# A change to a kernel

A Trainium2 kernel in raw Bass. Each change is traced through the code before it is run; then its result is given, and at the end why.

## The inputs

From the reference program:

~~~python
kernel_name = 'mk_vit_tower_d1_tok_img256_03ee64'
~~~

The reference program's inputs, by name, type and shape:

~~~text
x: float32 [4, 256, 56, 56]
L0_tok_w1: float32 [768, 256]
L0_tok_b1: float32 [768]
L0_tok_w2: float32 [256, 256]
L0_tok_b2: float32 [256]
L0_tok_pos_emb: float32 [7, 7]
L0_attn_qkv_w: float32 [256, 768]
L0_attn_qkv_b: float32 [768]
L0_attn_proj_w: float32 [256, 256]
L0_attn_proj_b: float32 [256]
L0_attn_rpb_table: float32 [127, 8]
L0_ffn_attention_mask: float32 [8, 1, 1, 4096]
L0_ffn_wr: float32 [256, 1]
L0_ffn_br: float32 [1]
L0_ffn_w1: float32 [256, 1024]
L0_ffn_b1: float32 [1024]
L0_ffn_w2: float32 [1024, 256]
L0_ffn_b2: float32 [256]
~~~

## The kernel

This version passes the check below. Parts that the changes do not touch are left out, as marked.

~~~python
from contextlib import ExitStack
import concourse.bass as bass
from concourse import mybir
ALU = mybir.AluOpType
ACT = mybir.ActivationFunctionType
AX = mybir.AxisListType
F32 = mybir.dt.float32
I32 = mybir.dt.int32
U32 = mybir.dt.uint32
F32R = mybir.dt.float32r
B = 4
C = 256
# ... lines 13 to 15 left out
NH = 8
DH = C // NH
WS = 4
GROUP = SIDE // 2 * WS
# ... lines 20 to 22 left out
CH = 448
# ... lines 24 to 28 left out
HG = NH // G
FIRST = 64
KT = 1 + (N - FIRST) // 128
SLOTS = 5
# ... lines 33 to 143 left out
def windows_and_qkv(nc, d, first):
    with ExitStack() as ctx:
# ... lines 146 to 162 left out
        prob = [sb(f"prob{i}", [GROUP, NH, GROUP]) for i in range(2)]
# ... lines 164 to 371 left out
        def _(pe):
# ... lines 373 to 402 left out
            def turn(n, half):
# ... lines 404 to 406 left out
                for h in range(NH):
                    mm = nc.tensor.transpose(ps_t[0:GROUP, h // 4, (h % 4) * GROUP:(h % 4 + 1) * GROUP],
                                             prob[half][:, h, :], ident[0:GROUP, 0:GROUP])
# ... lines 410 to 679 left out
        def _(act):
# ... lines 681 to 691 left out
            def exps(n, half):
                k = 2 * n + half
                act.wait_ge(shifted, ONE + k + 1)
                nc.scalar.activation(prob[half][:, :, :], logit[half][:, :, :], ACT.Exp).then_inc(prob_ready, 1)
            def keep_t(n, half):
                k = 2 * n + half
                act.wait_ge(t_ready, ONE + k + 1)
                nc.scalar.activation(probT[half][:, :, :].rearrange("p (a h) k -> p a (h k)", a=2),
                                     ps_t[0:GROUP, :, 0:4 * GROUP], ACT.Copy).then_inc(t_kept, 1)
            def keep_sums(n, half):
                k = 2 * n + half
                act.wait_ge(o_ready, ONE + k + 1)
                act.wait_ge(normalized, ONE + k - half)
                nc.scalar.activation(sums[half][:, :], ps_t[:, 0, 0:2 * CT * GROUP], ACT.Copy).then_inc(o_kept, 1)
            def keep(m, job, bank):
                act.wait_ge(q_ready, ONE + QK * m + job + 1)
                act.wait_ge(lo_ready, ONE + QK * m + job - job % 2)
                nc.scalar.activation(full[job % 2][:, :], bank[:, 0:CH], ACT.Identity, bias=bias_col2[:, job:job + 1],
                                     scale=SCALE if job < CT else 1.0).then_inc(full_ready, 1)
            def norm_rows(m):
                act.wait_ge(off_ready, ONE + m + 1)
                act.wait_ge(xT_ready, ONE + CT * m)
                for r in range(NQ):
                    nc.scalar.activation(xn[:, r, :], h1[:, r, :], ACT.Identity, bias=off[:, r:r + 1],
                                         scale=rstd[:, r:r + 1]).then_inc(xn_ready, 1)
            def keep_xT(m):
                act.wait_ge(v2_ready, ONE + 2 * m)
                for c in range(CT):
                    act.wait_ge(xT_ready, ONE + CT * m + c + 1)
                    nc.scalar.activation(xnT[:, c, :], ps_q[:, c, 0:CH], ACT.Copy).then_inc(xT_kept, 1)
            third = ps_t[:, 1, :]
            bank = [ps_q[:, i, :] for i in range(2)]
            def one(m, units, norm, project, last=False):
                n, before = 2 * m, m - 2
                if project:
                    keep(before, 0, third)
                if units:
                    keep_qk(n + 1, 1, 1, 0)
                    keep_t(n, 0)
                    exps(n, 1)
                    keep_sums(n, 0)
                if project:
                    keep(before, 1, bank[1])
                if units:
                    keep_t(n, 1)
                    if not last:
                        keep_qk(n + 2, 0, 0, 0)
                    keep_sums(n, 1)
                    exps(n + 1, 0)
                    n = n + 1
                if project:
                    keep(before, 2, third)
                if units and not last:
                    keep_qk(n + 1, 0, 1, 1)
                if project:
                    keep(before, 3, bank[0])
                if units:
                    keep_t(n, 0)
                if norm:
                    norm_rows(m - 1)
                if units:
                    exps(n, 1)
                    keep_sums(n, 0)
                    keep_t(n, 1)
                    if not last:
                        keep_qk(n + 2, 1, 0, 1)
                if norm:
                    keep_xT(m - 1)
                if units:
                    keep_sums(n, 1)
                    if not last:
                        exps(n + 1, 0)
            keep_qk(FIRST_UNIT, 0, 0, 0)
            keep_qk(FIRST_UNIT, 0, 1, 1)
            keep_qk(1, 1, 0, 1)
            exps(0, 0)
            rounds(act, one)
PHASES = B * G
GROUP_BLOCKS = [range(-(-7 * s // 2), -(-7 * (s + 1) // 2)) for s in range(PER_IMAGE)]
TILE_BLOCK = [7 * s // 2 for s in range(PER_IMAGE)]
# ... lines 772 to 778 stand in the diff
        entries += [("max", s, r, j, c) for r in blocks[:MORE] for j in range(HG) for c in range(PER_IMAGE)]
        for p in range(2):
            entries += [("max", s, r, j, c) for r in blocks[MORE:] for j in (2 * p, 2 * p + 1) for c in range(PER_IMAGE)]
            entries.append(("turn", s, p))
    for e in [e for e in entries if e[0] == "turn"]:
        at = entries.index(e)
        entries.remove(e)
        entries.insert(min(len(entries), at + TURN_AFTER), e)
    maxes, need = 0, [MAX_EACH * (blocks[-1] + 1) + spill for blocks, spill in zip(GROUP_BLOCKS, SPILLS)]
    need[-1] -= SPILLS[-1]
    for n, e in enumerate(entries):
        maxes += e[0] == "max"
        if maxes == need[len(ends)] and (n + 1 == len(entries) or entries[n + 1][0] == "max"):
            ends.append(n + 1)
    begins = [SPILLS[-1]] + ends[:-1]
    slots = [[(e, 0) for e in range(a, z)] for a, z in zip(begins, ends)]
    slots[-1] += [(e, 1) for e in range(SPILLS[-1])]
    return entries, slots
def full_attention(nc, d, first_phase):
    with ExitStack() as ctx:
        sb = lambda n, s, t=F32: ctx.enter_context(nc.sbuf_tensor(n, s, t))
        ps = lambda n, s: ctx.enter_context(nc.psum_tensor(n, s, F32))
        sems = []
        def sem(name):
            sems.append(ctx.enter_context(nc.semaphore(name)))
            return sems[-1]
        keys = [first_phase.keys, sb("keys1", [STACK + 1, HG, N], F32R)]
        queries = [first_phase.queries, sb("queries1", [STACK + 1, HG, AHEAD], F32R)]
        values = [sb(f"values{u}", [128, KT, HG * DH]) for u in range(2)]
        corner_hi, corner_lo = first_phase.corner_hi, first_phase.corner_lo
        prob = sb("prob3", [128, SLOTS, HG, CH])
        tile_sum = [sb(f"tile_sum{i}", [128, HG, CH]) for i in range(2)]
        ident_r = sb("ident_r", [128, 128], F32R)
        ones = sb("ones3", [128, 2, DH])
        tops = sb("tops", [BLK, HG, 4, PER_IMAGE])
        shift = sb("shift", [BLK, 2, KT, 2])
        shift_rows = [sb(f"shift_rows{p}", [8, BLK], F32R) for p in range(2)]
        den = sb("den3", [128, CH])
        out = [sb(f"out{i}", [128, CH]) for i in range(2)]
        SB = 3
        MB = 3
        ps_s = ps("ps_s3", [128, SB, 512])
        ps_m = ps("ps_m", [128, MB, 512])
        ps_o = ps("ps_o", [128, 512])
        ps_d = ps("ps_d", [128, 512])
        s_ready, exp_done, tile_used, d_used, summed = (
            sem("s_ready3"), sem("exp_done"), sem("tile_used"), sem("d_used"), sem("summed"))
        m_ready, m_used, shift_ready = sem("m_ready"), sem("m_used"), sem("shift_ready")
        id_zero, id_set, idr_set, ones_set, rows_set, tops_set = (
            sem("id_zero3"), sem("id_set3"), sem("idr_set"), sem("ones_set3"), sem("rows_set"), sem("tops_set"))
        k_in = [first_phase.k_in, [sem(f"k_in1_{j}") for j in range(HG)]]
        v_in = [sem(f"v_in{u}") for u in range(2)]
        q_in = [first_phase.q_in, [sem(f"q_in1_{pair}") for pair in range(2)]]
        corner_in, ahead_in = first_phase.corner_in, sem("ahead_in")
        shift_in = [sem(f"shift_in{p}") for p in range(2)]
        o_kept, den_kept, recip_done, out_ready = sem("o_kept3"), sem("den_kept"), sem("recip_done"), sem("out_ready")
        out_out = [sem(f"out_out{u}") for u in range(2)]
        HALVES = PER_IMAGE * PHASES
        TILES = HG * KT
        SUMS = len(SUM_TILES)
        D_ITEMS = SUMS + 1
        BEHIND = SLOTS - 1
        RECIPS = 8
        NORMALIZE_AT = 21
        ROUND = G * PER_IMAGE
        entries, slots = max_entries()
        ENTRIES = len(entries)
        assert ENTRIES % MB == 0
        ADDS = [len(tiles) - 1 for tiles in SUM_TILES]
        ADDS_HALF = sum(ADDS)
        start_counts(nc, sems, {tile_used: BEHIND})
        block = ctx.enter_context(nc.Block())
        class Half:
            def __init__(self, n, k):
                q, r = divmod(k, ROUND)
                self.h = n * ROUND + k
                self.hm = r
                self.s = r % PER_IMAGE
                self.g = r // PER_IMAGE
                self.b = n + q
                self.p = n * G + (G * q + self.g)
                self.u = self.g
                self.v = r % 2
                self.has_before = not (n is FIRST_ROUND and k == 0)
                self.has_next = not (n is FIRST_ROUND and k == HALVES - 1)
        FIRST_ROUND = 0
        def halves(engine, half):
            half(Half(FIRST_ROUND, 0))
            with engine.Fori(0, B - 1) as n:
                for k in range(1, ROUND + 1):
                    half(Half(n, k))
            for k in range((B - 1) * ROUND + 1, B * ROUND):
                half(Half(FIRST_ROUND, k))
        def after(x):
            n = Half(FIRST_ROUND, x.hm + 1)
            n.h = x.h + 1
            wraps = x.s == PER_IMAGE - 1
            n.p = x.p + int(wraps)
            n.b = x.b + int(wraps and x.g == 1)
            return n
        def last_phase(x):
            return isinstance(x.h, int) and x.h >= HALVES - PER_IMAGE
        def score_bank(hm, i):
            return (i + hm) % SB
        def bank_before(hm, i):
            if i >= SB:
                return i - SB + 1
            before = (hm - 1) % ROUND
            return max(k for k in range(TILES) if score_bank(before, k) == score_bank(hm, i)) + 1 - TILES
        def keys_of(t):
            return (0, FIRST) if t == 0 else (FIRST + 128 * (t - 1), 128)
        def entry_of_turn(s, p):
            return entries.index(("turn", s, p))
        def added(t):
            n = 0
            for tiles, adds in zip(SUM_TILES, ADDS):
                if t in tiles:
                    return n + max(1, tiles.index(t))
                n += adds
        @block.sync
        def _(sp):
            def load_keys(x, j):
                for row, part in ((0, 0), (DH, 1), (2 * DH, 0)):
                    sp.dma_start(keys[x.u][row:row + DH, j, :].bitcast(F32),
                                 d.k[x.g, part, j * DH:(j + 1) * DH, bass.ds(x.b * N, N)]).then_inc(k_in[x.u][j], 16)
            def load_values(x):
                cols = slice(x.g * HG * DH, (x.g + 1) * HG * DH)
                sp.dma_start(values[x.u][0:FIRST, 0, :], d.v_rows[x.b, 0:FIRST, cols]).then_inc(v_in[x.u], 16)
                sp.dma_start(values[x.u][:, 1:KT, :],
                             d.v_rows[x.b, FIRST:N, cols].rearrange("(t p) c -> p t c", p=128)).then_inc(v_in[x.u], 16)
            def load_queries(x):
                at = BLK * TILE_BLOCK[x.s]
                w = min(AHEAD, N - at)
                for pair in range(2):
                    rows = slice(2 * pair * DH, 2 * (pair + 1) * DH)
                    for row, part in ((0, 0), (DH, 0), (2 * DH, 1)):
                        sp.dma_start(queries[x.v][row:row + DH, 2 * pair:2 * pair + 2, 0:w].bitcast(F32),
                                     d.q[x.g, part, rows, bass.ds(x.b * N + at, w)].rearrange("(j d) n -> d j n", j=2)
                                     ).then_inc(q_in[x.v][pair], 16)
            def load_ahead(x):
                for row, part in ((0, 0), (DH, 0), (2 * DH, 1)):
                    sp.dma_start(queries[1 - x.v][row:row + DH, :, OWN * BLK:AHEAD].bitcast(F32),
                                 d.q[x.g, part, :, bass.ds(x.b * N, MORE * BLK)].rearrange("(j d) n -> d j n", j=HG)
                                 ).then_inc(ahead_in, 16)
            def load_corner(x):
                sp.dma_start(corner_hi[:, :, :].bitcast(F32), d.corner[x.g, :, 0]).then_inc(corner_in, 16)
                sp.dma_start(corner_lo[:, :, :].bitcast(F32), d.corner[x.g, :, 1]).then_inc(corner_in, 16)
            def shifts(x, p):
                sp.wait_ge(m_used, ONE + ENTRIES * x.p + entry_of_turn(x.s, p) + 1)
                for j in range(2):
                    sp.dma_start(queries[x.v][STACK:STACK + 1, 2 * p + j, 0:OWN * BLK].bitcast(F32),
                                 shift_rows[p][j:8:2, :].bitcast(F32)).then_inc(shift_in[p], 16)
            def store(x):
                sp.wait_ge(out_ready, ONE + x.h + 1)
                sp.dma_start(d.a2[G * PER_IMAGE * x.b + G * x.s + x.g], out[x.v][:, :]).then_inc(out_out[x.v], 16)
            def half(x):
                y = after(x)
                if x.has_next:
                    sp.wait_ge(s_ready, ONE + TILES * x.h)
                    load_queries(y)
                    if y.s == PER_IMAGE - 1 and not last_phase(y):
                        load_ahead(after(y))
                    more = not last_phase(x)
                    if more and x.s < HG:
                        load_keys(phase_after(x), x.s)
                    if more and x.s == 1:
                        load_corner(phase_after(x))
                    if more and x.s == HG:
                        load_values(phase_after(x))
                    shifts(y, 0)
                if x.has_before:
                    store(half_before(x))
                if x.has_next:
                    shifts(y, 1)
            def phase_after(x):
                y = Half(FIRST_ROUND, (x.hm // PER_IMAGE + 1) * PER_IMAGE)
                y.p, y.b = x.p + 1, x.b + x.g
                return y
            def half_before(x):
                y = Half(FIRST_ROUND, (x.hm - 1) % ROUND)
                y.h = x.h - 1
                y.b = x.b - int(x.hm == 0)
                return y
            first = Half(FIRST_ROUND, 0)
            load_values(first)
            for p in range(2):
                shifts(first, p)
            halves(sp, half)
            store(Half(FIRST_ROUND, HALVES - 1))
            for u in range(2):
                sp.wait_ge(out_out[u], ONE + 8 * HALVES)
        @block.gpsimd
        def _(pool):
            nc.gpsimd.memset(out[0][:, 0:128], 0.0).then_inc(id_zero, 1)
            pool.wait_ge(id_zero, ONE + 1)
            nc.gpsimd.affine_select(out=out[0][:, 0:128], in_=out[0][:, 0:128], compare_op=ALU.not_equal, fill=1.0,
                                    base=0, pattern=[[-1, 128]], channel_multiplier=1).then_inc(id_set, 1)
            pool.wait_ge(id_set, ONE + 1)
            nc.gpsimd.tensor_copy(ident_r[:, :], out[0][:, 0:128]).then_inc(idr_set, 1)
            pool.wait_ge(idr_set, ONE + 1)
            nc.gpsimd.memset(ones[:, 1, :], 1.0).then_inc(rows_set, 1)
            for u in range(2):
                pool.wait_ge(rows_set, ONE + u + 1)
                nc.gpsimd.memset(keys[u][STACK:STACK + 1, :, :].bitcast(F32), 1.0).then_inc(rows_set, 1)
            def normalize(h, v):
                pool.wait_ge(recip_done, ONE + RECIPS * (h + 1))
                nc.gpsimd.tensor_tensor(out[v][:, :], out[v][:, :], den[:, :], ALU.mult).then_inc(out_ready, 1)
            def half(x):
                n = 0
                for k, tiles in enumerate(SUM_TILES):
                    if x.has_before or k > 1:
                        pool.wait_ge(d_used, ONE + x.h * D_ITEMS + (k if k > 1 else k - 1))
                    for before, t in zip(tiles, tiles[1:]):
                        pool.wait_ge(exp_done, ONE + x.h * TILES + HG * (t + 1))
                        left = prob[:, before % SLOTS, :, :]
                        if before != tiles[0]:
                            pool.wait_ge(summed, ONE + x.h * ADDS_HALF + n)
                            left = tile_sum[k % 2][:, :, :]
                        nc.gpsimd.tensor_tensor(tile_sum[k % 2][:, :, :], left, prob[:, t % SLOTS, :, :],
                                                ALU.add).then_inc(summed, 1)
                        n += 1
                        if t == NORMALIZE_AT and x.has_before:
                            normalize(x.h - 1, 1 - x.v)
            half(Half(FIRST_ROUND, 0))
            half(Half(FIRST_ROUND, 1))
            with pool.Fori(1, HALVES // 2) as h:
                for v in range(2):
                    x = Half(FIRST_ROUND, 2 + v)
                    x.h = 2 * h + v
                    half(x)
            normalize(HALVES - 1, (HALVES - 1) % 2)
        @block.tensor
        def _(pe):
            pe.wait_ge(idr_set, ONE + 1)
            def score(x, t, j):
                at, k = keys_of(t)
                i = HG * t + j
                if t == 0 and j % 2 == 0:
                    pe.wait_ge(shift_in[j // 2], ONE + 32 * (x.h + 1))
                if x.has_before or i >= SB:
                    pe.wait_ge(exp_done, ONE + x.h * TILES + bank_before(x.hm, i))
                o = ps_s[0:k, score_bank(x.hm, i), :]
                last = t == KT - 1 and x.s == 0
                own = (CH * x.s) % BLK
                mm = nc.tensor.matmul(o[:, 0:CH], keys[x.u][:, j, at:at + k], queries[x.v][:, j, own:own + CH],
                                      start=True, stop=not last, skip_group_check=last)
                if last:
                    for part in (corner_hi, corner_lo):
                        mm = nc.tensor.matmul(o[:, 0:BLK], ident_r[:, :], part[:, j, :],
                                              start=False, stop=part is corner_lo, skip_group_check=True)
                mm.then_inc(s_ready, 1)
            def weigh(x, t):
                pe.wait_ge(exp_done, ONE + x.h * TILES + HG * (t + 1))
                if t == 0:
                    pe.wait_ge(o_kept, ONE + x.h)
                    if x.s == 0:
                        pe.wait_ge(v_in[x.u], ONE + 32 * (x.b + 1))
                for j in range(HG):
                    mm = nc.tensor.matmul(ps_o[j * DH:(j + 1) * DH, 0:CH], values[x.u][:, t, j * DH:(j + 1) * DH],
                                          prob[:, t % SLOTS, j, :], start=(t == 0), stop=(t == KT - 1))
                mm.then_inc(tile_used, 1)
            def total(x, k):
                if k == 0:
                    pe.wait_ge(den_kept, ONE + x.h)
                else:
                    pe.wait_ge(summed, ONE + x.h * ADDS_HALF + sum(ADDS[:k]))
                for j in range(HG):
                    moving = prob[:, 0, j, :] if k == 0 else tile_sum[(k - 1) % 2][:, j, :]
                    mm = nc.tensor.matmul(ps_d[j * DH:(j + 1) * DH, 0:CH], ones[:, int(k > 0), :], moving,
                                          start=(k == 0), stop=(k == SUMS))
                mm.then_inc(d_used, 1)
            def fill(y, e, next_phase):
                kind, group, *what = entries[e]
                p = y.p + next_phase
                if not (isinstance(p, int) and p == 0 and e < MB):
                    pe.wait_ge(m_used, ONE + ENTRIES * p + e - MB + 1)
                if kind == "turn":
                    pair, = what
                    pe.wait_ge(shift_ready, ONE + 2 * PER_IMAGE * p + 2 * group + pair + 1)
                    base = TILE_BLOCK[group]
                    nc.tensor.transpose(ps_m[0:8, e % MB, 0:BLK],
                                        shift[:, pair, base:base + 4, :].rearrange("q b j -> q (b j)"),
                                        ident_r[:, :].bitcast(F32)).then_inc(m_ready, 1)
                    return
                r, j, c = what
                u, v = (y.u + next_phase) % 2, (y.v + group + PER_IMAGE * next_phase - y.s) % 2
                very_first = isinstance(p, int) and p == 0 and group == 0
                ahead = r in GROUP_BLOCKS[group][:MORE] and not very_first
                if group == 0 and r == 0 and c == 0:
                    pe.wait_ge(k_in[u][j], ONE + 48 * (y.b + int(next_phase and y.g == 1) + 1))
                    if j == 0 and not very_first:
                        pe.wait_ge(ahead_in, ONE + 48 * p)
                if j % 2 == 0 and c == 0 and r == (0 if very_first else GROUP_BLOCKS[group][MORE]):
                    pe.wait_ge(q_in[v][j // 2], ONE + 24 * (y.h - y.v) + 48)
                tile = queries[1 - v if ahead else v]
                at = BLK * (OWN + r - GROUP_BLOCKS[group][0] if ahead else r - TILE_BLOCK[group])
                rows = min(BLK, N - BLK * r)
                corner = r == 0 and c == PER_IMAGE - 1
                if corner and j == 0:
                    pe.wait_ge(corner_in, ONE + 32 * (p + 1))
                o = ps_m[0:rows, e % MB, :]
                mm = nc.tensor.matmul(o[:, 0:CH], tile[0:STACK, j, at:at + rows], keys[u][0:STACK, j, c * CH:(c + 1) * CH],
                                      start=True, stop=not corner, skip_group_check=corner)
                if corner:
                    mm = nc.tensor.matmul(o[:, CH - BLK:CH], corner_hi[:, j, :], ident_r[:, :],
                                          start=False, stop=True, skip_group_check=True)
                mm.then_inc(m_ready, 1)
            bursts = {i: [] for i in range(TILES)}
            for t in range(KT):
                i = HG * (t + 1) + 3
                bursts[i % TILES].append((weigh, t, i >= TILES))
            bursts[HG * 4 + 3].append((total, 0, False))
            for k, tiles in enumerate(SUM_TILES):
                i = HG * tiles[-1] + 15
                while not bursts[i % TILES]:
                    i += 1
                bursts[i % TILES].append((total, k + 1, i >= TILES))
            for i in bursts:
                bursts[i].sort(key=lambda item: not item[2])
            def half(x):
                y = after(x)
                slot = [(e, n) for e, n in slots[y.s] if not (n and last_phase(y))] if x.has_next else []
                done = 0
                for i in range(TILES):
                    score(x, i // HG, i % HG)
                    while done < len(slot) and (done + 1) * TILES <= (i + 1) * len(slot):
                        fill(y, *slot[done])
                        done += 1
                    for what, k, of_before in bursts[i]:
                        if not of_before:
                            what(x, k)
                        elif x.has_before:
                            what(before(x), k)
            def before(x):
                y = Half(FIRST_ROUND, (x.hm - 1) % ROUND)
                y.h = x.h - 1
                return y
            for e in range(slots[0][-1][0] + 1):
                fill(Half(FIRST_ROUND, 0), e, 0)
            pe.wait_ge(ones_set, ONE + 5)
            pe.wait_ge(rows_set, ONE + 3)
            halves(pe, half)
            end = Half(FIRST_ROUND, HALVES - 1)
            weigh(end, KT - 1)
            for i in range(TILES):
                for what, k, of_before in bursts[i]:
                    if of_before and what is total:
                        total(end, k)
        @block.scalar
        def _(act):
            def keep_den(h):
# ... lines 1130 to 1132 left out
            def half(x):
                for t in range(KT):
                    at, k = keys_of(t)
                    act.wait_ge(tile_used, ONE + x.h * KT + t)
                    if t > SLOTS:
                        act.wait_ge(summed, ONE + x.h * ADDS_HALF + added(t - SLOTS))
                    elif t == SLOTS:
                        act.wait_ge(d_used, ONE + x.h * D_ITEMS + 1)
                    elif x.has_before:
                        act.wait_ge(summed, ONE + (x.h - 1) * ADDS_HALF + added(t + KT - SLOTS))
                    for j in range(HG):
                        i = HG * t + j
                        act.wait_ge(s_ready, ONE + x.h * TILES + i + 1)
                        nc.scalar.activation(prob[0:k, t % SLOTS, j, :], ps_s[0:k, score_bank(x.hm, i), 0:CH],
# ... lines 1147 to 1152 left out
        def _(dve):
# ... lines 1154 to 1203 left out
            nc.vector.memset(prob[FIRST:128, 0, :, :], 0.0).then_inc(ones_set, 1)
# ... lines 1205 to 1248 left out
def gated_ffn(nc, d):
    with ExitStack() as ctx:
# ... lines 1251 to 1256 left out
        assert 2 * KEPT == N and sum(FFN_TILES) * ROWS == B * KEPT
# ... lines 1258 to 1297 left out
        sized, above, equal, fits, chosen, left, far, moved, slot = (
            sb(n, [QT, TILES]) for n in ("sized", "above", "equal", "fits", "chosen", "left", "far", "moved", "slot"))
# ... lines 1300 to 1338 left out
        def tiles_done(u):
            return sum(FFN_TILES[v] for v in range(u % 2, u + 1, 2))
        @block.sync
        def _(sp):
# ... lines 1343 to 1382 left out
            for i in range(2):
                sp.wait_ge(out_out[i], 16 * sum(FFN_TILES[i::2]))
# ... lines 1385 to 1603 left out
        def _(dve):
# ... lines 1605 to 1666 left out
            def search(b, s):
# ... lines 1668 to 1702 left out
                else:
                    ranks = ps_c[0:QT, in_ranks]
                    then(b, nc.vector.tensor_tensor(left[:, :], local[:, :], ranks, ALU.subtract))
                    then(b, nc.vector.tensor_scalar(left[:, :], left[:, :], float(KEEP), None, ALU.add))
                    then(b, nc.vector.tensor_scalar(far[:, :], left[:, :], float(KEPT), float((B - 1) * KEPT), ALU.is_ge,
                                                    ALU.mult))
                    then(b, nc.vector.tensor_tensor(left[:, :], left[:, :], far[:, :], ALU.add))
                    then(b, nc.vector.tensor_tensor(moved[:, :], ranks, left[:, :], ALU.subtract))
                    then(b, nc.vector.tensor_tensor(moved[:, :], moved[:, :], chosen[:, :], ALU.mult))
                    then(b, nc.vector.tensor_tensor(slot[:, :], left[:, :], moved[:, :], ALU.add))
# ... lines 1713 to 1831 left out
~~~

## The check

Each version is built for the chip and then run in the instruction-level simulator with its race detector on. The run must end, and the outputs must be finite and agree with the reference within bounds. A version can fail by a data race, a semaphore race, a deadlock, NaN or inf, wrong values, a read of memory that it has not written, or a refusal by the build. The simulator fills memory that was never written with NaN and refuses most reads of bytes that still belong to an earlier tile. The race detector takes semaphore waits and drains, with what follows from them, as order. Queue order serves between TensorE's matmuls and transposes, except in the row-tile case below; on another engine it does not order a compute instruction's write after an earlier compute instruction's read, whatever the distance. It also counts as data races, when nothing orders them, two engines on one PSUM bank and 32-partition quadrant, reads included; two matmuls from different row tiles of one tiling mode into one bank and quadrant; and two Pool instructions in which different Q7 cores both read or both write the same 16 partitions, the cores being counted from each operand's start partition. A wait on an engine's compute instruction covers its earlier compute instructions. Most reads of SBUF or PSUM bytes last written under another tensor's name are refused, padding included.

## Change 1, to the kernel above

~~~diff
--- before.py
+++ after.py
@@ -772,7 +772,8 @@
 MAX_EACH = HG * PER_IMAGE
 SPILLS = [8, 24, 12, 28, 16, 32, 20]
 TURN_AFTER = 3
-SUM_TILES = [(1, 2, 3, 4)] + [(t, t + 1, t + 2) for t in range(5, 23, 3)] + [(23, 24)]
+SUM_SIZES = (4, 3, 4, 3, 3, 4, 3)
+SUM_TILES = [tuple(range(1 + sum(SUM_SIZES[:k]), 1 + sum(SUM_SIZES[:k + 1]))) for k in range(len(SUM_SIZES))]
 def max_entries():
     entries, ends = [], []
     for s, blocks in enumerate(GROUP_BLOCKS):
~~~

### Trace

1. The diff has one hunk.
   - `SUM_TILES` becomes a list built from `SUM_SIZES = (4, 3, 4, 3, 3, 4, 3)`.
   - It feeds `SUMS`, `D_ITEMS`, `ADDS`, `ADDS_HALF`, `added`, the Pool adds into `tile_sum[k % 2]`, the PE `total` bursts, and the counts of `summed` and `d_used`.

2. Values. The sizes sum to 24, which gives (1..4), (5..7), (8..11), (12..14), (15..17), (18..21), (22..24). The old list had eight groups ending in (20,21,22), (23,24). With TILES = 100 and KT = 25, tiles 1..24 are each covered once and tile 0 goes through `total(x, 0)`. `SUMS` goes 8 to 7, `D_ITEMS` 9 to 8, `ADDS` is [3,2,3,2,2,3,2], and `ADDS_HALF` goes 16 to 17.

3. Are `prob` slots still released correctly? `added(t)` returns `n + max(1, tiles.index(t))`. Tile 11 gives 5 + 3 = 8, the add that reads it. Tile 22 gives 15 + 1 = 16, the first add of group 6, which reads tiles 22 and 23. For t < 5 in a later half, ACT waits on `added(t + KT - SLOTS)`, tiles 20..24, which occupy slots 0..4. Tile 5 waits on `d_used` h*8 + 1, the reader of tile 0. Closed by `added`.

4. Burst positions. `i = HG * tiles[-1] + 15` gives 31, 43, 59, 71, 83, 99, 111 for totals 1..7. Each index is of the form 4m + 3 and already holds a `weigh`, so the `while` never advances. Only 111 wraps: total 7 runs at i = 11 of the next half. The sort places it ahead of `weigh(x, 1)`.

5. Could the longer groups deadlock? Group 4 (tile 15) on Pool needs `d_used` h*8 + 4, so totals 0..3, the last at i = 59. ACT's tile 20 (i = 80) is the first to need `added(15)`, so PE is past 59. Group 5 needs total 4 at 71 while tile 23 starts at i = 92. Group 6 needs total 5 at 83 while its first dependent exp is i = 108. Total 6 at i = 99 needs tile 21, exps through 87. No cycle appears in the printed lines. `NORMALIZE_AT` = 21 is still a non-first member of (18..21), so `normalize` runs once per half.

6. Is `tile_sum` reuse inside a half protected? Sum k overwrites sum k-2. That sum is read by `total(x, k-1)`, whose completion is count k. Pool waits `x.h * D_ITEMS + k` for k > 1. Closed there.

7. Is reuse across halves protected? The wait is `ONE + x.h * D_ITEMS + (k if k > 1 else k - 1)`. At k = 0 that is h*D_ITEMS - 1.
   - Before: eight sums. The last user of `tile_sum[0]` was sum 6, read by total 7, count 8 = 9 - 1. The wait covered it.
   - Now: seven sums. The last user of `tile_sum[0]` is sum 6 (6 % 2 = 0), read by `total(before, 7)` through `tile_sum[(k - 1) % 2]` = `tile_sum[0]`, count 8 = D_ITEMS. For h = 1 the wait is ONE + 7, which covers totals 0..6 only. Total 6 reads `tile_sum[1]`.
   So the wait falls one short: the next half's first Pool add writes `tile_sum[0]` with no `d_used` order against the PE read.

8. Does another wait close it? The add for (1, 2) waits `exp_done` h*100 + 12, exps 0..11 of the new half. Exp 11 needs `s_ready` of score 11. PE issues score 11, then fills, then `total(before, 7)`, so that chain ends before the read. ACT's tile 2 waits `tile_used` at h*25 + 2; with the initial BEHIND = 4 this covers old weighs up to tile 22, all issued before burst 11. It also waits `summed` for `added(22)`, a Pool count, not a PE read. Pool has no other wait before the add, since `normalize` comes only at t = 21.

9. The hidden ACT lines around `keep_den` could order it only by waiting for total 7 before exp 11. Score 11 itself waits for exps through 8 (`bank_before` = 9), so such a wait would have to sit exactly between exps 9 and 11. No printed line shows that.

10. Other crossing: k = 1 writes `tile_sum[1]` and waits h*D_ITEMS, all totals of the prior half, which is more than enough. The PE drain loop at the end still issues `total(end, 7)` after `weigh(end, 24)`. `start=(k == 0)`, `stop=(k == SUMS)` stay consistent over `ps_d`.

11. Weighing. No deadlock or slot fault was found. The odd group count breaks the two-buffer parity between halves. Starting at h = 1, Pool's write of `tile_sum[0]` is unordered against PE's matmuls reading sum 6. Wrong denominators could follow, but the race detector meets the unordered pair first. Forecast: a data race on `tile_sum0`.

Verdict before the run: it fails with a data race (chance of passing: 4 in 100).

### Result

The version failed with a data race.

~~~text
RaceCondition: Single-core race (core 0)
WRITE(tile_sum0) without proper synchronization with prior op READ(tile_sum0) which is PE instruction #5645, but this WRITE is only synchronized with PE instructions through #5643.
Prior Instruction I-5112 :  PE Matmult wait:S[summed]>=R[PE_tmp_5109] out=[dt.float32@ps_d_set:[[512, 32], [1, 448]]] in=[dt.float32@tile_sum0_set:[[1792, 128], [1, 448]], dt.float32@ones3_set+32:[[64, 128], [1, 32]]] start_tensor_calc=False stop_tensor_calc=True tile_size=(128, 32) tile_position=(0, 0) 
Current Instruction I-3830 :  PL TensorTensor wait:S[exp_done]>=113 out=[dt.float32@tile_sum0_set:[[1792, 128], [1, 1792]]] in=[dt.float32@prob3_set+1792:[[8960, 128], [1, 1792]], dt.float32@prob3_set+3584:[[8960, 128], [1, 1792]]] op=AluOpType.add  update:S[summed]++1
~~~

## Trying a fix

Step 7 found it: I-3830, waiting `exp_done` 113, is half 1's first add into `tile_sum0`; I-5112, with stop set, reads it in the old half's total 7. The wait at `k - 1` stops one short; the first add needs `x.h * D_ITEMS`.

~~~diff
--- before.py
+++ after.py
@@ -989,5 +989,5 @@
                 for k, tiles in enumerate(SUM_TILES):
                     if x.has_before or k > 1:
-                        pool.wait_ge(d_used, ONE + x.h * D_ITEMS + (k if k > 1 else k - 1))
+                        pool.wait_ge(d_used, ONE + x.h * D_ITEMS + (k if k > 1 else 0))
                     for before, t in zip(tiles, tiles[1:]):
                         pool.wait_ge(exp_done, ONE + x.h * TILES + HG * (t + 1))
~~~

The first add now waits for all eight `d_used` counts of the old half, total 7 included; sum 1 keeps its wait. Total 7 sits at burst 11 and needs only old sums, while new exps first need a new add at tile 6, from score 24, so no cycle appears. Later counts come from PE after the counted ones. The left-out users of `d_used` likely follow `D_ITEMS`; a fixed number there is the main risk, and it is small. Chance of passing: 92 in 100.

The patched version passed the check.

The run confirms that the patched version passes; it was not run on a chip. The patch cures the fault: total 7 is exactly the item that the first add lacked, so no surplus order is added at seven sums. It gives up the overlap of that add with the previous half's last total, and with an even number of sums it would wait for one item more than needed. The forecast guessed at left-out users of `d_used`; no printed line needs another mend.

## Why change 1 failed

The rule comes from the code: a new sum may be started in a `tile_sum` buffer only after the `total` that reads the buffer's previous sum. Before the change an even number of sums made the last sum of a half use `tile_sum[1]`, so the wait at `k - 1` could leave the last total running beside the next half's first add.

A chip is exposed too (not run): the last add's `summed` releases total 7 while Pool may already start overwriting its operand; the Trainium skill says engines synchronise only through semaphores.

The trace in hindsight. Step 7 decided it, and step 8 eliminated the exp chain, since score 11 precedes that total. Recounted: group sizes, `ADDS_HALF` 17, burst indices 31 to 111, `bank_before` 9 and the `tile_used` reach to weigh 22 all hold. Step 9 rested on the left-out `keep_den` lines; the result settles that nothing there orders the read. Its range is off by one: score 11 needs only exps 0 to 8, so such a wait could also stand between exps 8 and 9. The no-deadlock finding of step 5 is supported by the patched version, which passed with the same group sizes and a longer wait at k = 0.

To carry over. When a change alters the number of items rotated through two buffers per iteration, recompute the buffer of the last items against the first items of the next iteration, and compare each reader's count with the reuse wait at k = 0 and k = 1.
